# Attention row maxima routed through a DRAM scratch, and score-slot prefilling extended across half and step boundaries

A Trainium2 kernel in raw Bass, reviewed for correctness before it was run.

## The reference

~~~python
import numpy as np
import jax
import jax.numpy as jnp
def _softmax(x, axis=-1):
    return jax.nn.softmax(x, axis=axis)
def _gelu(x):
    return jax.nn.gelu(x, approximate=True)
def _silu(x):
    return jax.nn.silu(x)
def _sigmoid(x):
    return jax.nn.sigmoid(x)
def _layernorm(x, axis=-1, eps=1e-05):
    m = jnp.mean(x, axis=axis, keepdims=True)
    v = jnp.var(x, axis=axis, keepdims=True)
    return (x - m) / jnp.sqrt(v + eps)
def _scatter_add(tgt, idx, src, axis=0):
    return tgt.at[idx].add(src)
def _segment_sum(src, seg, n):
    return jax.ops.segment_sum(src, seg, n)
kernel_name = 'mk_lm_tower_d1_tok_ids512_r4_483175'
def setup_inputs(seed: int=0):
    np.random.seed(seed)
    _w = jnp.asarray
    def _rec_inputs():
        import jax
        import jax.numpy as jnp
        _rk = jax.random.key(seed)
        x = jax.random.randint(jax.random.fold_in(_rk, 1), (2, 1024), 0, 125, jnp.int32)
        return x
    x = _rec_inputs()
    def _L0_tok_setup():
        import jax, jax.numpy as jnp
        import numpy as np
        VOCAB = 125
        DIM = 128
        CONTEXT = 2
        GROUPS = DIM // 4
        key = jax.random.key(seed)
        k1, k2, k3 = jax.random.split(key, 3)
        y = jax.random.randint(k1, (64, 512), 0, VOCAB, dtype=jnp.int64)
        emb_table = jax.random.normal(k2, (VOCAB, DIM), dtype=jnp.float32)
        conv_w = jax.random.normal(k3, (DIM, DIM // GROUPS, CONTEXT), dtype=jnp.float32) * 0.1
        return {'y': y, 'emb_table': emb_table, 'conv_w': conv_w}
    _L0_tok_all = _L0_tok_setup()
    _L0_tok_in = {k: v for k, v in _L0_tok_all.items() if k in ('emb_table', 'conv_w')}
    del _L0_tok_all
    def _L0_attn_setup():
        import jax, jax.numpy as jnp
        import numpy as np
        DIM = 128
        HEADS = 8
        DIM_HEAD = 64
        INNER = HEADS * DIM_HEAD
        key = jax.random.key(seed)
        kx, kq, kk, kv, ko = jax.random.split(key, 5)
        x = jax.random.normal(kx, (2, 1024, DIM), dtype=jnp.float32)
        lim = float(np.sqrt(6.0 / (DIM + INNER)))
        Wq = jax.random.uniform(kq, (INNER, DIM), minval=-lim, maxval=lim, dtype=jnp.float32)
        Wk = jax.random.uniform(kk, (INNER, DIM), minval=-lim, maxval=lim, dtype=jnp.float32)
        Wv = jax.random.uniform(kv, (INNER, DIM), minval=-lim, maxval=lim, dtype=jnp.float32) * 0.67
        lim_o = float(np.sqrt(6.0 / (INNER + DIM)))
        Wo = jax.random.uniform(ko, (DIM, INNER), minval=-lim_o, maxval=lim_o, dtype=jnp.float32) * 0.67
        return {'x': x, 'Wq': Wq, 'Wk': Wk, 'Wv': Wv, 'Wo': Wo}
    _L0_attn_all = _L0_attn_setup()
    _L0_attn_in = {k: v for k, v in _L0_attn_all.items() if k in ('Wq', 'Wk', 'Wv', 'Wo')}
    del _L0_attn_all
    def _L0_ffn_setup():
        import jax, jax.numpy as jnp
        import numpy as np
        MICRO_BATCHES = 2
        TOP_K = 2
        D = 128
        E = 8
        B, S = (8, 2048)
        key = jax.random.key(seed)
        ks = jax.random.split(key, 12)
        s = 0.02
        return {'x': jax.random.normal(ks[0], (B, S, D), dtype=jnp.float32), 'ln_g': jnp.ones((D,), jnp.float32), 'ln_b': jnp.zeros((D,), jnp.float32), 'attn_w': jax.random.normal(ks[1], (D, D), jnp.float32) * s, 'attn_b': jnp.zeros((D,), jnp.float32), 'gate_w': jax.random.normal(ks[2], (E, D), jnp.float32) * s, 'fc1_w': jax.random.normal(ks[3], (E, 4 * D, D), jnp.float32) * s, 'fc1_b': jnp.zeros((E, 4 * D), jnp.float32), 'fc2_w': jax.random.normal(ks[4], (E, D, 4 * D), jnp.float32) * s, 'fc2_b': jnp.zeros((E, D), jnp.float32), 'next_w': jax.random.normal(ks[5], (D, D), jnp.float32) * s, 'next_b': jnp.zeros((D,), jnp.float32)}
    _L0_ffn_all = _L0_ffn_setup()
    _L0_ffn_in = {k: v for k, v in _L0_ffn_all.items() if k in ('ln_g', 'ln_b', 'attn_w', 'attn_b', 'gate_w', 'fc1_w', 'fc1_b', 'fc2_w', 'fc2_b', 'next_w', 'next_b')}
    del _L0_ffn_all
    return {'x': x, 'L0_tok_emb_table': _L0_tok_in['emb_table'], 'L0_tok_conv_w': _L0_tok_in['conv_w'], 'L0_attn_Wq': _L0_attn_in['Wq'], 'L0_attn_Wk': _L0_attn_in['Wk'], 'L0_attn_Wv': _L0_attn_in['Wv'], 'L0_attn_Wo': _L0_attn_in['Wo'], 'L0_ffn_ln_g': _L0_ffn_in['ln_g'], 'L0_ffn_ln_b': _L0_ffn_in['ln_b'], 'L0_ffn_attn_w': _L0_ffn_in['attn_w'], 'L0_ffn_attn_b': _L0_ffn_in['attn_b'], 'L0_ffn_gate_w': _L0_ffn_in['gate_w'], 'L0_ffn_fc1_w': _L0_ffn_in['fc1_w'], 'L0_ffn_fc1_b': _L0_ffn_in['fc1_b'], 'L0_ffn_fc2_w': _L0_ffn_in['fc2_w'], 'L0_ffn_fc2_b': _L0_ffn_in['fc2_b'], 'L0_ffn_next_w': _L0_ffn_in['next_w'], 'L0_ffn_next_b': _L0_ffn_in['next_b']}
def reference(x, L0_tok_emb_table, L0_tok_conv_w, L0_attn_Wq, L0_attn_Wk, L0_attn_Wv, L0_attn_Wo, L0_ffn_ln_g, L0_ffn_ln_b, L0_ffn_attn_w, L0_ffn_attn_b, L0_ffn_gate_w, L0_ffn_fc1_w, L0_ffn_fc1_b, L0_ffn_fc2_w, L0_ffn_fc2_b, L0_ffn_next_w, L0_ffn_next_b):
    import jax
    import jax.numpy as jnp
    def _L0_tok_ref(y, emb_table, conv_w):
        import jax, jax.numpy as jnp
        import numpy as np
        VOCAB = 125
        DIM = 128
        CONTEXT = 2
        GROUPS = DIM // 4
        mask = y >= 0
        emb = emb_table[jnp.clip(y, 0)] * mask[..., None].astype(emb_table.dtype)
        x = jnp.transpose(emb, (0, 2, 1))
        x = jnp.pad(x, ((0, 0), (0, 0), (CONTEXT - 1, 0)))
        out = jax.lax.conv_general_dilated(x, conv_w, window_strides=(1,), padding='VALID', dimension_numbers=('NCH', 'OIH', 'NCH'), feature_group_count=GROUPS)
        out = jnp.transpose(out, (0, 2, 1))
        return jax.nn.relu(out)
    def _L0_attn_ref(x, Wq, Wk, Wv, Wo):
        import jax, jax.numpy as jnp
        import numpy as np
        DIM = 128
        HEADS = 8
        DIM_HEAD = 64
        INNER = HEADS * DIM_HEAD
        scale = DIM_HEAD ** (-0.5)
        b, n, _ = x.shape
        def proj(W):
            t = jnp.einsum('bnc,ec->bne', x, W)
            return t.reshape(b, n, HEADS, DIM_HEAD).transpose(0, 2, 1, 3)
        q, k, v = (proj(Wq), proj(Wk), proj(Wv))
        dots = jnp.einsum('bhqd,bhkd->bhqk', q, k) * scale
        attn = jax.nn.softmax(dots, axis=-1)
        out = jnp.einsum('bhqk,bhkd->bhqd', attn, v)
        out = out.transpose(0, 2, 1, 3).reshape(b, n, INNER)
        out = jnp.einsum('bne,ce->bnc', out, Wo)
        return out + x
    def _L0_ffn_ref(x, ln_g, ln_b, attn_w, attn_b, gate_w, fc1_w, fc1_b, fc2_w, fc2_b, next_w, next_b):
        import jax, jax.numpy as jnp
        import numpy as np
        MICRO_BATCHES = 2
        TOP_K = 2
        D = 128
        E = 8
        B, S = (8, 2048)
        b, s, d = x.shape
        xf = x.reshape(b * s, d)
        mu = jnp.mean(xf, axis=-1, keepdims=True)
        var = jnp.var(xf, axis=-1, keepdims=True)
        normed = (xf - mu) / jnp.sqrt(var + 1e-05) * ln_g + ln_b
        x_attn = normed @ attn_w.T + attn_b + xf
        logits = x_attn @ gate_w.T
        _scores, _indices = jax.lax.top_k(logits, TOP_K)
        e = fc1_w.shape[0]
        t = b * s // (MICRO_BATCHES * e)
        tok = x_attn.reshape(MICRO_BATCHES, e, t, d)
        h = jnp.einsum('meti,ehi->meth', tok, fc1_w) + fc1_b[None, :, None, :]
        h = jax.nn.gelu(h, approximate=False)
        y = jnp.einsum('meth,edh->metd', h, fc2_w) + fc2_b[None, :, None, :]
        yf = y.reshape(b * s, d)
        out = jax.nn.gelu(yf @ next_w.T + next_b, approximate=False)
        return out.reshape(b, s, d)
    h = _L0_tok_ref(x, L0_tok_emb_table, L0_tok_conv_w)
    h = h + _L0_attn_ref(_layernorm(h, axis=-1), L0_attn_Wq, L0_attn_Wk, L0_attn_Wv, L0_attn_Wo)
    h = h + _L0_ffn_ref(_layernorm(h, axis=-1), L0_ffn_ln_g, L0_ffn_ln_b, L0_ffn_attn_w, L0_ffn_attn_b, L0_ffn_gate_w, L0_ffn_fc1_w, L0_ffn_fc1_b, L0_ffn_fc2_w, L0_ffn_fc2_b, L0_ffn_next_w, L0_ffn_next_b)
    return h
_drawn_inputs = setup_inputs
def setup_inputs(seed=0):
    import zlib
    import numpy as np
    out = dict(_drawn_inputs(seed))
    spreads = {'L0_ffn_ln_g': (1.0, 0.6),
     'L0_ffn_ln_b': (0.0, 0.8),
     'L0_ffn_attn_b': (0.0, 0.8),
     'L0_ffn_fc1_b': (0.0, 0.8),
     'L0_ffn_fc2_b': (0.0, 0.8),
     'L0_ffn_next_b': (0.0, 0.8)}
    factors = {'L0_attn_Wq': 3.886,
     'L0_attn_Wk': 3.827,
     'L0_ffn_attn_w': 8.0,
     'L0_ffn_fc1_w': 8.0,
     'L0_ffn_fc2_w': 8.0,
     'L0_ffn_next_w': 5.117}
    for name, (base, spread) in spreads.items():
        noise = np.random.default_rng([zlib.crc32(name.encode()), seed]).standard_normal(out[name].shape)
        drawn = base * np.exp(spread * noise) if base else spread * noise
        out[name] = jnp.asarray(drawn.astype(out[name].dtype))
    for name, factor in factors.items():
        out[name] = (out[name] * factor).astype(out[name].dtype)
    return out
~~~

## The kernel before

This version passed the check below.

Parts that the change does not touch are left out, as marked.

~~~python
from contextlib import ExitStack
import concourse.bass as bass
from concourse import mybir
F32 = mybir.dt.float32
F32R = mybir.dt.float32r
I32 = mybir.dt.int32
ALU = mybir.AluOpType
ACT = mybir.ActivationFunctionType
AX = mybir.AxisListType
C = 128
B, S = 2, 1024
HEADS, D = 8, 64
PAIRS = HEADS // 2
STEPS = B * PAIRS
CHUNK = 128
NCH = B * S // CHUNK
KCH = S // CHUNK
GROUP = 4
NG = NCH // GROUP
E, HID = 8, 512
HC = HID // 128
DUOS = B * E // 2
TAPS = 2
EPS = 1e-5
SCALE = float(D) ** -0.5
BANK = 512
SLOTS = 3
UNITS = 2 * KCH
PARTS = KCH
TILES = KCH
CONV_BANK = (0, 1, 6, 7)
MAXES = [(v, qc, keys) for v in range(STEPS) for qc in range(KCH) for keys in range(2)]
AHEAD = 12
ROW_COUNT = 16 * 2 * GROUP
WARM_START = 7
IDS_BANK = (4, 5, 6, 7)
VOCAB_ROWS = 128
EARLY_EXPERTS, LATE_EXPERTS = range(4), range(4, E)
LATE_FEATURES = ("features",)
PROLOGUE = ([("k", 0), ("q", 0)] + [("max", *m) for m in MAXES[:6]] + [LATE_FEATURES]
            + [("max", *m) for m in MAXES[6:AHEAD]])
VALUES_BEHIND = {("q", 0): (0, 1), ("max", *MAXES[2]): (2, 3, 4, 5), ("max", *MAXES[5]): (6, 7),
                 ("max", *MAXES[7]): (8, 9, 10, 11), ("max", *MAXES[10]): (12, 13, 14, 15)}
EXP_TABLE_BEHIND = ("max", *MAXES[6])
FFN_ITEMS = {(STEPS - 1, 0): [("wo",)], (STEPS - 1, 3): [("nt",)], (STEPS - 1, 5): [("xa",)], (STEPS - 1, 6): [("last den", 0)]}
PREFILLED = (2, 4, 6)
UNFILLED = ((0, 2, 0), (STEPS - 1, 4, 0), (STEPS - 1, 4, 1))
def units_of(s, part):
    return [(s, 2 * (part % 4) + i, part // 4) for i in range(2)]
def beside_values(s, part):
    items = []
    if part == 0 and s + 1 < STEPS:
        items += [("k", s + 1), ("q", s + 1)]
    if part == 3 and s > 0:
        items.append(("den", s - 1))
    return items + FFN_ITEMS.get((s, part), [])
def part_items(s, part):
    maxes = [("max", *m) for m in MAXES[AHEAD + 2 * (s * PARTS + part):][:2]]
    items = maxes[:1]
    items += [("exp", *u) for u in units_of(s, part)] + maxes[1:]
    beside = beside_values(s, part)
    items += beside
    if part % 4 < 3:
        items.append(("fill", *units_of(s, part + 1)[0]))
    if s > 0 or part > 0:
        items += [("pv", *u) for u in units_of(*divmod(s * PARTS + part - 1, PARTS))]
    if part == 0 and s > 0:
        items.append(("o", s - 1, 1))
    if part == 4:
        items += [("o", s, 0)] * (s + 1 < STEPS) + [("inv", s - 1)] * (s > 0)
    if s == STEPS - 1 and part in (1, 2, 3):
        items.append(("norms", part))
    return items
def step_items(s):
    items = [item for part in range(PARTS) for item in part_items(s, part)]
    if s == STEPS - 1:
        items += [("join",)] + [("pv", *u) for u in units_of(s, PARTS - 1)] + [("hidden",), ("last den", 1)]
    return items
NO_SLOT = ("join", "hidden", "pv", "o", "inv", "norms", "fill")
def numbered(items, first):
    n = first
    for item in items:
        if item[0] in NO_SLOT:
            yield item, None
        else:
            yield item, n
            n += 1
STEP_ITEMS = [step_items(s) for s in range(STEPS)]
FIRST = [len(PROLOGUE)]
for items_of_step in STEP_ITEMS:
    FIRST.append(FIRST[-1] + len([i for i in items_of_step if i[0] not in NO_SLOT]))
ALL_ITEMS = PROLOGUE + [i for items_of_step in STEP_ITEMS for i in items_of_step if i[0] not in NO_SLOT]
FIRST_SLOT, LATE_SLOT, SUMS_SLOT = ((FIRST[-1] - 3 + i) % SLOTS for i in range(3))
def unit(s, kc, half):
    return s * UNITS + half * KCH + kc
WHOLE_SLOT = ("exp", "max", "k", "q")
FILLED = [item[1:] for n, item in enumerate(ALL_ITEMS)
          if item[0] == "exp" and item[2] in PREFILLED and item[1:] not in UNFILLED and ALL_ITEMS[n - SLOTS][0] in WHOLE_SLOT]
def filled_up_to(turn):
    return len([u for u in FILLED if 2 * u[0] + u[2] <= turn])
def tile_added(s, kc):
    return s // 2 * (KCH - 1) + (kc - 1 if kc > 1 else kc + 1)
def sums_made(s, half):
    return s // 2 * (KCH - 1) + (KCH - 3 if (s, half) == (STEPS - 1, 1) else KCH - 1)
def build(nc, x, tables, w_in, wo_in, small_in, next_b, fc_in, out):
    VOCAB = VOCAB_ROWS
    with ExitStack() as ctx:
        def sem(name):
            return ctx.enter_context(nc.semaphore(name))
        def sb(name, shape, dt=F32, scope=ctx):
            return scope.enter_context(nc.sbuf_tensor(name, shape, dt))
        slots = [ctx.enter_context(nc.psum_tensor(f"slot{i}", [128, 2 * BANK], F32)) for i in range(SLOTS)]
        acc_o = ctx.enter_context(nc.psum_tensor("acc_o", [128, 2 * BANK], F32))
        def bank(k):
            t = slots[k // 2] if k < 2 * SLOTS else acc_o
            return t[:, (k % 2) * BANK:(k % 2 + 1) * BANK]
        ident = sb("ident", [128, 128])
        ones = sb("ones", [128, D])
# ... lines 119 to 139 left out
        with ExitStack() as att:
# ... lines 141 to 146 left out
            def operands(p, scope):
                return [sb(f"{name}{p}", [128, S], F32R, scope) for name in ("q_round", "q_rest", "k_round", "k_rest", "max_rows_of")]
            probs = [sb(f"probs{i}", [128, 2, BANK], F32, att) for i in range(TILES)]
            half_maxes = sb("half_maxes", [128, 2, KCH, 2], F32, att)
            maxes = sb("maxes", [128, 2, KCH], F32R, att)
            max_planes = [sb(f"max_plane{i}", [128, 2 * BANK], F32, att) for i in range(2)]
            minus_rows = sb("minus_rows", [128, CHUNK], F32R, att)
            odd_operands = operands(1, att)
            with ExitStack() as early:
                xR = sb("xR", [C, B * S], F32R, early)
                xL = sb("xL", [C, B * S], F32R, early)
                q_round, q_rest, k_round, k_rest, max_rows_of = zip(operands(0, early), odd_operands)
                wR = sb("wR", [C, 2, PAIRS, 2 * D], F32R, early)
                wL = sb("wL", [C, 2, PAIRS, 2 * D], F32R, early)
# ... lines 161 to 166 left out
        hidT = [wide[i].rearrange("p (e r n) -> p e r n", e=2, r=HC) for i in range(2)]
        yT = [wide[2][:, i * 2 * CHUNK:(i + 1) * 2 * CHUNK] for i in range(2)]
        z_pre = [wide[2][:, (i + 2) * 2 * CHUNK:(i + 3) * 2 * CHUNK].rearrange("p (e c) -> p e c", e=2) for i in range(2)]
        z_act = [wide[3][:, i * 2 * CHUNK:(i + 1) * 2 * CHUNK].rearrange("p (e c) -> p e c", e=2) for i in range(2)]
        out_sb = [wide[3][:, (i + 2) * 2 * CHUNK:(i + 3) * 2 * CHUNK].rearrange("p (e c) -> p e c", e=2) for i in range(2)]
        flat = attn_out[:, :, :].rearrange("p s n -> p (s n)")
        h0 = flat[:, 0:NCH * C].rearrange("p (t c) -> p t c", c=C)
        x1 = flat[:, NCH * C:2 * NCH * C].rearrange("p (t c) -> p t c", c=C)
        PAD = 2 * NCH * C
        onehot = flat[:, PAD:PAD + B * (S + 1)].rearrange("p (b n) -> p b n", b=B)
        ids_rows = residual[0:NG, 0:GROUP, :].rearrange("p t c -> p (t c)")
        ids_whole, row_select = xL[0:NG, 0:BANK], xL[0:NG, BANK:BANK + NG]
        vflat = v_all[:, :, :, :].rearrange("p s k d -> p (s k d)")
# ... lines 180 to 182 left out
        def expert(e):
            return fc_early[:, e] if e in EARLY_EXPERTS else fc_late[:, e - LATE_EXPERTS[0]]
        fc1_b_col = small[:, 2 * C:2 * C + E * HC]
        fc2_b_col = small[:, 2 * C + 32:2 * C + 40]
# ... lines 187 to 206 left out
        maxed = sem("maxed")
        max_joined = sem("max_joined")
        rows_loaded = sem("rows_loaded")
        rows_stored, plane_loaded, filled_in = sem("rows_stored"), sem("plane_loaded"), sem("filled_in")
        summed = [[sem(f"summed_{p}_{half}") for half in ("low", "high")] for p in ("even", "odd")]
        den_copied = sem("den_copied")
# ... lines 213 to 230 left out
        def release(item):
            kind = item[0]
            if kind == "exp":
                return exped, unit(*item[1:]) + 1
            if kind in "qk":
                return split, 2 * item[1] + (1 if kind == "k" else 2)
            if kind == "max":
                return maxed, MAXES.index(item[1:]) + 1
            if kind == "features":
                return x_rest, NG
            if kind == "wo":
                return h1_made, 2
            if kind == "nt":
                return normT_made, 1
            if kind == "xa":
                return xa_made, 2
            return (inverted, STEPS + item[1]) if kind == "last den" else (den_copied, item[1] + 1)
        def head_rows(h):
            return slice(h * D, (h + 1) * D)
        last_pair = sums[STEPS % 2][0]
        duo_slots, late_slot = (slots[FIRST_SLOT], slots[SUMS_SLOT]), slots[LATE_SLOT]
        rows_dram = nc.dram_tensor("rows_scratch", [2, 2, BANK], F32, kind="Internal").ap()
        inv_dram = nc.dram_tensor("inv_scratch", [128, 2 * S // 128], F32, kind="Internal").ap()
        out_d = out.rearrange("b (j e p) c -> b j p e c", e=2, p=CHUNK)
        block = ctx.enter_context(nc.Block())
        @block.sync
        def _(sp):
            sp.dma_start(ids_rows.bitcast(I32), x.rearrange("b (g n) -> (b g) n", g=NG // B)).then_inc(ids_loaded, 16)
            sp.wait_ge(w_loaded, 48)
            sp.dma_start(small[:, :], small_in).then_inc(small_loaded, 16)
            sp.dma_start(next_b_row[:, :], next_b.rearrange("(a c) -> a c", a=1).partition_broadcast(128)
                         .rearrange("p a c -> p (a c)")).then_inc(small_loaded, 16)
            sp.dma_start(woT[:, :, :], wo_in).then_inc(wo_loaded, 16)
            def spread(s):
                sp.wait_ge(den_copied, s + 1)
                sp.dma_start(den_flat[:, :], den_sb[0:128:32, :]).then_inc(den_spread, 16)
                sp.wait_ge(inverted, s + 1)
                sp.dma_start(inv_dram[:, :], inv_flat[:, :]).then_inc(inv_stored, 16)
                sp.wait_ge(inv_stored, s * 16 + 16)
                if s > 0:
                    sp.wait_ge(normalised, s)
                for h in range(2):
                    sp.dma_start(inv_sb[h * D:(h + 1) * D, :],
                                 inv_dram[h * 64:(h + 1) * 64, :].rearrange("(a p) n -> a (p n)", a=1)
                                 .partition_broadcast(D).rearrange("p a n -> p (a n)")).then_inc(inv_loaded, 16)
            def max_rows(v, half):
                i = 2 * v + half
                if i > 0:
                    sp.wait_ge(max_joined, GROUP + i)
                if i > 0:
                    sp.wait_ge(rows_loaded, ROW_COUNT * i)
                for c in range(GROUP):
                    qc = half * GROUP + c
                    if i == 0:
                        sp.wait_ge(max_joined, c + 1)
                    for h in range(2):
                        sp.dma_start(max_rows_of[v % 2][h * D:h * D + 1, qc * CHUNK:(qc + 1) * CHUNK].bitcast(F32),
                                     maxes[:, h, qc:qc + 1].bitcast(F32)).then_inc(rows_loaded, 16)
                sp.wait_ge(rows_loaded, ROW_COUNT * (i + 1))
                if i > 1:
                    sp.wait_ge(plane_loaded, 16 * (i - 1))
                sp.dma_start(rows_dram[half], max_rows_of[v % 2][0:128:D, half * BANK:(half + 1) * BANK].bitcast(F32)).then_inc(rows_stored, 16)
                sp.wait_ge(rows_stored, 16 * i + 16)
                if i > 1:
                    sp.wait_ge(filled_in, filled_up_to(i - 2))
                sp.dma_start(max_planes[half][:, :], rows_dram[half:half + 1].rearrange("a h n -> a (h n)").partition_broadcast(128)
                             .rearrange("p a n -> p (a n)")).then_inc(plane_loaded, 16)
            def load_experts(which, loaded):
                for e in which:
                    sp.dma_start(expert(e), fc_in[e]).then_inc(loaded, 16)
            sp.wait_ge(pads_made, 1)
            max_rows(0, 0)
            early, late = list(EARLY_EXPERTS), list(LATE_EXPERTS)
            for s in range(STEPS):
                max_rows(s, 1)
                if s > 0:
                    spread(s - 1)
                if s + 1 < STEPS:
                    max_rows(s + 1, 0)
                if s == PAIRS:
                    sp.wait_ge(pv_done, unit(PAIRS, 0, 0))
                if s in (PAIRS, PAIRS + 1):
                    load_experts(early[s % PAIRS * 2:][:2], fc_loaded[0])
                elif s == STEPS - 2:
                    sp.wait_ge(split, 2 * STEPS)
                    load_experts(late[:2], fc_loaded[1])
            load_experts(late[2:], fc_loaded[1])
            for d in range(DUOS):
                if d < DUOS - 1:
                    sp.wait_ge(out_made, d + 1)
                else:
                    sp.wait_ge(last_out_made, 1)
                sp.dma_start(out_d[d // (DUOS // B), d % (DUOS // B)], out_sb[d % 2]).then_inc(out_stored[d % 2], 16)
            for stored in out_stored:
                sp.wait_ge(stored, 16 * DUOS // 2)
        @block.tensor
        def _(pe):
            def keep_warm(count, to):
                for _ in range(count):
                    pe.matmul(to[:, 0:128], ident[:, :], ident[:, :], start=True, stop=True)
            pe.wait_ge(consts_made, 1)
            keep_warm(WARM_START, bank(2))
            pe.wait_ge(ids_made, 1)
            for g in range(NG):
                pe.matmul(bank(IDS_BANK[g]), row_select[:, g:g + 1].broadcast_to([NG, 128]), ids_whole,
                          start=True, stop=True).then_inc(ids_spread, 1)
            pe.wait_ge(tables_loaded, 16)
            pe.matmul(bank(3)[:, 0:TAPS * C], embT, convT, start=True, stop=True).then_inc(folded_ready, 1)
            def conv(b):
                for g in range(b * NG // B, (b + 1) * NG // B):
                    pe.wait_ge(onehot_made, (g + 2) if b == 0 else NG + 1)
                    for j in range(GROUP):
                        c0 = (g * GROUP + j) * CHUNK - b * S
                        for t in range(TAPS):
                            last = pe.matmul(bank(CONV_BANK[g])[:, j * C:(j + 1) * C], onehot[:, b, c0 + t:c0 + t + CHUNK],
                                             folded[:, t * C:(t + 1) * C], start=(t == 0), stop=(t == TAPS - 1))
                    last.then_inc(conv_filled, 1)
# ... lines 348 to 350 left out
            def x_to_features(g, to):
                for j in range(GROUP):
                    last = pe.transpose(to[:, j * CHUNK:(j + 1) * CHUNK], x1[:, g * GROUP + j, :], ident[:, :])
                return last
            def values(t):
                if t == 0:
# ... lines 357 to 360 left out
                if t >= 2:
                    pe.wait_ge(v_sb, t - 1)
                rows = slice(t * CHUNK, (t + 1) * CHUNK)
                for i, (xs, ws) in enumerate(((xR, wvR), (xL, wvR), (xR, wvL))):
                    last = pe.matmul(bank(6 + t % 2), xs[:, rows], ws[:, :], start=(i == 0), stop=(i == 2))
                last.then_inc(v_filled, 1)
            for g in range(NG // B):
                pe.wait_ge(x_normed, GROUP * (g + 1))
                x_to_features(g, bank(CONV_BANK[g])).then_inc(xt_filled, 1)
            def prep_item(item, slot):
# ... lines 371 to 374 left out
                if kind in "qk":
                    w = "qk".index(kind)
                    for half in range(2):
                        if v == 0 and kind == "k":
                            pe.wait_ge(x_rest, half + 1)
                        cols = slice(v // PAIRS * S + half * BANK, v // PAIRS * S + (half + 1) * BANK)
# ... lines 381 to 383 left out
                elif kind == "features":
                    pe.wait_ge(x_late_normed, 1)
                    for g in range(NG // B, NG):
                        last = x_to_features(g, slot[:, g % (NG // B) * BANK:(g % (NG // B) + 1) * BANK])
                else:
                    _, _, qc, half = item
                    if qc == 0 and half == 0:
                        pe.wait_ge(rounded, 2 * v + 2)
                    for h in range(2):
                        last = pe.matmul(slot[:, h * BANK:(h + 1) * BANK],
                                         q_round[p][head_rows(h), qc * CHUNK:(qc + 1) * CHUNK],
                                         k_round[p][head_rows(h), half * BANK:(half + 1) * BANK], start=True, stop=True)
                last.then_inc(filled, 1)
            def wo_half(b, half, slot):
                for j in range(half * GROUP, (half + 1) * GROUP):
                    for r in range(PAIRS):
                        last = pe.matmul(slot[:, j * C:(j + 1) * C], attn_out[:, b * PAIRS + r, j * CHUNK:(j + 1) * CHUNK],
                                         woT[:, r, :], start=(r == 0), stop=(r == PAIRS - 1))
                return last
            def norm_transposed(b, slot):
                pe.wait_ge(n2_made, KCH * (b + 1))
                for j in range(KCH):
                    last = pe.transpose(slot[:, j * CHUNK:(j + 1) * CHUNK], normed2[:, j, :], ident[:, :])
                return last
            def xa_half(b, half, slot):
                cols = slice(half * BANK, (half + 1) * BANK)
                if half == 0:
                    pe.wait_ge(normT_made, b + 1)
                    pe.wait_ge(n1_made, KCH * (b + 1))
                pe.matmul(slot[:, cols], attn_wT, normT[:, cols], start=True, stop=False, skip_group_check=True)
                for j in range(half * GROUP, (half + 1) * GROUP):
                    last = pe.matmul(slot[:, j * CHUNK:(j + 1) * CHUNK], h1n[:, j, :], ident[:, :],
                                     start=False, stop=True, skip_group_check=True)
                return last
            def ffn_item(item, slot):
                kind = item[0]
                if kind == "wo":
                    pe.wait_ge(normalised, PAIRS)
                    pe.wait_ge(wo_loaded, 16)
                    wo_half(0, 0, slot)
                    last = wo_half(0, 1, slot)
                elif kind == "nt":
                    last = norm_transposed(0, slot)
                else:
                    pe.wait_ge(small_loaded, 32)
                    xa_half(0, 0, slot)
                    last = xa_half(0, 1, slot)
                last.then_inc(filled, 1)
            def scores(item, slot):
                _, s, kc, half = item
                p, keys, cols = s % 2, slice(kc * CHUNK, (kc + 1) * CHUNK), slice(half * BANK, (half + 1) * BANK)
                if kc == 0 and half == 0:
                    pe.wait_ge(split, 2 * s + 2)
                terms = [(k_round[p], q_round[p]), (k_round[p], q_rest[p]), (k_rest[p], q_round[p])]
                ahead = item[1:] in FILLED
                if not ahead:
                    terms.append((minus_rows, max_rows_of[p]))
                for i, (ks, qs) in enumerate(terms):
                    if i == 3 and kc == 0:
                        pe.wait_ge(rows_loaded, ROW_COUNT * (2 * s + half + 1))
                    for h in range(2):
                        stationary = ks[head_rows(h), :] if i == 3 else ks[head_rows(h), keys]
                        last = pe.matmul(slot[:, h * BANK:(h + 1) * BANK], stationary, qs[head_rows(h), cols],
                                         start=(i == 0 and not ahead), stop=(i == len(terms) - 1), skip_group_check=ahead)
                last.then_inc(filled, 1)
            def weigh_values(item):
                _, s, kc, half = item
                cols = slice(half * BANK, (half + 1) * BANK)
                pe.wait_ge(exped, unit(s, kc, half) + 1)
                if kc == 0 and s > 0:
                    pe.wait_ge(o_copied, 2 * s - 1 + half)
                for h in range(2):
                    last = pe.matmul(acc_o[head_rows(h), cols], v_all[:, s, kc, head_rows(h)],
                                     probs[unit(s, kc, half) % TILES][:, h, :], start=(kc == 0), stop=(kc == KCH - 1))
                last.then_inc(pv_done, 1)
            def denominators(s, slot):
                for half in range(2):
                    pe.wait_ge(summed[s % 2][half], sums_made(s, half))
                for half in range(2):
                    for h in range(2):
                        quad = 32 * (2 * h + half)
                        last = pe.matmul(slot[quad:quad + 32, 0:BANK], ones[:, 0:32], sums[s % 2][half][:, h, :], start=True, stop=True)
                last.then_inc(filled, 1)
            def last_denominators(half, slot):
                s = STEPS - 1
                parts = [sums[s % 2][half]]
                pe.wait_ge(summed[s % 2][half], sums_made(s, half))
                if half == 1:
                    pe.wait_ge(joined, 1)
                    parts.append(last_pair)
                for h in range(2):
                    for i, part in enumerate(parts):
                        last = pe.matmul(slot[head_rows(h), 0:BANK], ones[:, :], part[:, h, :],
                                         start=(i == 0), stop=(i == len(parts) - 1))
                last.then_inc(filled, 1)
            def hidden(d):
# ... lines 480 to 491 left out
                for i in range(2):
                    b, e = d // (DUOS // B), d % (DUOS // B) * 2 + i
                    toks = slice(b * S + e * CHUNK, b * S + (e + 1) * CHUNK)
                    for r in range(HC):
                        last = pe.matmul(slot[:, i, r], expert(e)[:, 0, r, :], xaT[:, toks], start=True, stop=True)
                last.then_inc(hid_filled, 1)
            def second(d):
# ... lines 499 to 501 left out
                for i in range(2):
                    e = d % (DUOS // B) * 2 + i
                    o = (d % 2) * BANK + i * CHUNK
                    for r in range(HC):
                        last = pe.matmul(acc_o[:, o:o + CHUNK], expert(e)[:, 1, r, :], hidT[d % 2][:, i, r, :],
                                         start=(r == 0), stop=(r == HC - 1))
                last.then_inc(y_filled, 1)
            def third(d):
                pe.wait_ge(y_made, d + 1)
                for i in range(2):
                    o = (d % 2) * BANK + 2 * CHUNK + i * C
                    last = pe.matmul(acc_o[:, o:o + C], yT[d % 2][:, i * CHUNK:(i + 1) * CHUNK], next_wT,
                                     start=True, stop=True)
                last.then_inc(z_filled, 1)
            for n, item in enumerate(PROLOGUE):
# ... lines 517 to 524 left out
            for s in range(STEPS):
                for item, n in numbered(STEP_ITEMS[s], FIRST[s]):
# ... lines 527 to 532 left out
                    slot = slots[n % SLOTS]
                    if item[0] == "exp" and item[1:] in FILLED:
                        pe.wait_ge(filled_in, FILLED.index(item[1:]) + 1)
                    else:
                        pe.wait_ge(*release(ALL_ITEMS[n - SLOTS]))
                    if item[0] == "exp":
# ... lines 539 to 543 left out
                    elif item[0] in ("wo", "nt", "xa"):
                        ffn_item(item, slot)
                    else:
                        prep_item(item, slot)
            def late_wo(half):
# ... lines 549 to 573 left out
        def _(act):
# ... lines 575 to 585 left out
            def x_sqrt(g):
                own = slice(g * GROUP % KCH, g * GROUP % KCH + GROUP)
                act.wait_ge(x_aggr, GROUP * (g + 1))
                act.activation(std[:, 0, own], mv[:, own, 1], ACT.Sqrt, bias=eps[:, 0:1]).then_inc(x_std, 1)
            act.wait_ge(w_loaded, 48)
# ... lines 591 to 602 left out
            def act_item(item, n):
# ... lines 604 to 618 left out
                elif kind in "qk":
                    act.wait_ge(filled, n + 1)
                    act.copy((q_round if kind == "q" else k_round)[item[1] % 2][:, :], slot[:, :]).then_inc(rounded, 1)
                elif kind == "den":
                    act.wait_ge(filled, n + 1)
# ... lines 624 to 649 left out
            def value_copy(t):
                b, kc = divmod(t, KCH)
                act.wait_ge(v_filled, t + 1)
                act.copy(v_all[:, b * PAIRS:(b + 1) * PAIRS, kc, :],
                         bank(6 + t % 2).rearrange("p (r d) -> p r d", r=PAIRS)).then_inc(v_sb, 1)
            def fill(unit_item):
                _, s, kc, half = unit_item
                n = ALL_ITEMS.index(("exp", s, kc, half))
# ... lines 658 to 675 left out
            for s in range(STEPS):
                for item, n in numbered(STEP_ITEMS[s], FIRST[s]):
                    if item[0] == "fill" and item[1:] in FILLED:
                        fill(item)
                    elif item[0] == "o":
                        o_copy(item[1], item[2])
# ... lines 682 to 728 left out
        def _(dve):
# ... lines 730 to 747 left out
            def x_statistics(g):
                if g == NG // B:
                    dve.wait_ge(x_normed, KCH)
                dve.wait_ge(h0_made, g + 1)
                chunks = range(g * GROUP, (g + 1) * GROUP)
                for t in chunks:
                    dve.bn_stats(stats[:, t % KCH, :], h0[:, t, :]).then_inc(x_stats, 1)
# ... lines 755 to 757 left out
            def x_inverse(g):
                own = slice(g * GROUP % KCH, g * GROUP % KCH + GROUP)
                dve.wait_ge(x_std, g + 1)
                dve.reciprocal(rstd[:, 0, own], std[:, 0, own]).then_inc(x_rstd, 1)
            def x_normalise(g):
                dve.wait_ge(x_rstd, g + 1)
                for t in range(g * GROUP, (g + 1) * GROUP):
                    dve.tensor_scalar(x1[:, t, :], h0[:, t, :], mv[:, t, 0:1], rstd[:, 0, t:t + 1],
                                      ALU.subtract, ALU.mult).then_inc(x_normed, 1)
            def x_rests(g, source):
                dve.wait_ge(x_rounded, g + 1)
                dve.tensor_tensor(xL[:, g * BANK:(g + 1) * BANK], source,
                                  xR[:, g * BANK:(g + 1) * BANK].bitcast(F32), ALU.subtract).then_inc(x_rest, 1)
            def weight_rests(w):
                dve.wait_ge(weights_sb, 2 - w)
                dve.tensor_tensor(wL[:, w, :, :], raw_w[:, w],
                                  wR[:, w, :, :].bitcast(F32), ALU.subtract).then_inc(w_rest, 1)
            def dve_item(item, n):
                kind, slot = item[0], slots[n % SLOTS]
                if kind == "features":
                    for g in range(NG // B, NG):
                        x_rests(g, slot[:, g % (NG // B) * BANK:(g % (NG // B) + 1) * BANK])
                elif kind in "qk":
                    v = item[1]
                    whole, rest = (q_round, q_rest) if kind == "q" else (k_round, k_rest)
                    dve.wait_ge(rounded, 2 * v + (1 if kind == "k" else 2))
                    dve.tensor_tensor(rest[v % 2][:, :], slot[:, :], whole[v % 2][:, :].bitcast(F32),
                                      ALU.subtract).then_inc(split, 1)
                elif kind == "max":
                    _, v, qc, keys = item
                    dve.wait_ge(filled, n + 1)
                    dve.reduce_max(half_maxes[:, :, qc, keys], slot[:, :].rearrange("p (h n) -> p h n", h=2),
                                   AX.X).then_inc(maxed, 1)
                    own, turn = slice(qc - GROUP + 1, qc + 1), 2 * v + qc // GROUP
                    if turn == 0:
                        own = slice(qc, qc + 1)
                    if keys == 1 and (turn == 0 or qc % GROUP == GROUP - 1):
                        dve.wait_ge(maxed, MAXES.index(item[1:]) + 1)
                        if turn > 1:
                            dve.wait_ge(rows_loaded, ROW_COUNT * (turn - 1))
                        dve.reduce_max(maxes[:, :, own], half_maxes[:, :, own, :], AX.X).then_inc(max_joined, 1)
                elif kind == "wo":
                    dve.wait_ge(filled, n + 1)
                    for half in range(2):
                        add_and_stats(0, half, slot)
                elif kind == "last den":
                    half = item[1]
                    cols = slice(half * BANK, (half + 1) * BANK)
                    dve.wait_ge(filled, n + 1)
                    dve.reciprocal(attn_out[:, STEPS - 1, cols], slot[:, 0:BANK]).then_inc(inverted, 1)
                    dve.wait_ge(inverted, STEPS + half)
                    dve.wait_ge(pv_done, unit(STEPS - 1, KCH - 1, half) + 1)
                    dve.tensor_tensor(attn_out[:, STEPS - 1, cols], acc_o[:, cols], attn_out[:, STEPS - 1, cols],
                                      ALU.mult).then_inc(last_normalised, 1)
            def join_last_pair():
                dve.wait_ge(den_copied, STEPS - 1)
                dve.wait_ge(exped, unit(STEPS - 1, KCH - 1, 1) + 1)
                dve.tensor_tensor(last_pair[:, :, :], probs[KCH - 2][:, :, :], probs[KCH - 1][:, :, :], ALU.add).then_inc(joined, 1)
            def invert(s):
                dve.wait_ge(den_spread, s * 16 + 16)
                dve.reciprocal(inv_flat[:, :], den_flat[:, :]).then_inc(inverted, 1)
            def add_and_stats(b, half, slot):
                own = range(half * GROUP, (half + 1) * GROUP)
                chunks = slice(b * KCH + half * GROUP, b * KCH + (half + 1) * GROUP)
                if b == 0 and half == 0:
                    dve.wait_ge(residual_made, NG)
                if b == 1 and half == 0:
                    dve.wait_ge(n1_made, KCH)
                dve.tensor_tensor(residual[:, chunks, :], slot[:, half * BANK:(half + 1) * BANK]
                                  .rearrange("p (t c) -> p t c", c=C), residual[:, chunks, :], ALU.add).then_inc(h1_made, 1)
                dve.wait_ge(h1_made, 2 * b + half + 1)
                for j in own:
                    dve.bn_stats(stats[:, j, :], residual[:, b * KCH + j, :]).then_inc(ln_stats, 1)
# ... lines 831 to 876 left out
            def y_bias(d):
# ... lines 878 to 881 left out
                dve.tensor_tensor(yT[d % 2].rearrange("c (e n) -> c e n", e=2),
                                  acc_o[:, (d % 2) * BANK:(d % 2) * BANK + 2 * CHUNK].rearrange("c (e n) -> c e n", e=2),
                                  fc2_b_col[:, e:e + 2].unsqueeze(2).broadcast_to([C, 2, CHUNK]), ALU.add).then_inc(y_made, 1)
            def z_bias(d):
                dve.wait_ge(z_filled, d + 1)
                if d >= 2:
                    dve.wait_ge(z_made, d - 1)
                dve.tensor_tensor(z_pre[d % 2],
                                  acc_o[:, (d % 2) * BANK + 2 * CHUNK:(d % 2 + 1) * BANK].rearrange("p (e c) -> p e c", e=2),
                                  next_b_row[:, :].unsqueeze(1).broadcast_to([128, 2, C]), ALU.add).then_inc(z_biased, 1)
            def late_add_and_stats(half):
# ... lines 893 to 916 left out
        def _(pool):
# ... lines 918 to 922 left out
            pool.wait_ge(zeroed, 1)
            pool.affine_select(out=ident[:, :], in_=ident[:, :], compare_op=ALU.not_equal, fill=1.0, base=0,
                               pattern=[[-1, 128]], channel_multiplier=1).then_inc(consts_made, 1)
            pool.memset(minus_rows[:, :].bitcast(F32), 0.0).then_inc(zeroed, 1)
# ... lines 927 to 982 left out
_OUT = ((2, 1024, 128), "float32")
# ... lines 984 to 1005 left out
def kernel(**inputs):
# ... lines 1007 to 1011 left out
    for name, a in laid_out(inputs).items():
        arrays[f"in_{name}"] = a
        args.append(nc.dram_tensor(f"in_{name}", a.shape, mybir.dt.from_np(a.dtype), kind="ExternalInput").ap())
    args.append(nc.dram_tensor("out_h", _OUT[0], mybir.dt.from_np(np.dtype(_OUT[1])), kind="ExternalOutput").ap())
# ... lines 1016 to 1019 left out
~~~

## The change

The change replaces eight small SBUF-to-SBUF row copies per turn with a few direct stores of `maxes` into `rows_dram`. Both the `max_rows_of` rows and the broadcast `max_planes` are then loaded from that scratch. It also prefills the slot of the first unit of each half except `(0, 0, 0)` with the negated maxima, so that `kc == 0` needs no fourth matmul term there. Semaphore thresholds move from `ROW_COUNT` to 16 per turn for loads and `rows_out(turn)` for stores.

~~~diff
--- before.py
+++ after.py
@@ -30,9 +30,10 @@
 TILES = KCH
 CONV_BANK = (0, 1, 6, 7)
 MAXES = [(v, qc, keys) for v in range(STEPS) for qc in range(KCH) for keys in range(2)]
 AHEAD = 12
-ROW_COUNT = 16 * 2 * GROUP
+def rows_out(turn):
+    return 16 * (GROUP + 2 * turn)
 WARM_START = 7
 IDS_BANK = (4, 5, 6, 7)
 VOCAB_ROWS = 128
 EARLY_EXPERTS, LATE_EXPERTS = range(4), range(4, E)
@@ -42,10 +43,10 @@
 VALUES_BEHIND = {("q", 0): (0, 1), ("max", *MAXES[2]): (2, 3, 4, 5), ("max", *MAXES[5]): (6, 7),
                  ("max", *MAXES[7]): (8, 9, 10, 11), ("max", *MAXES[10]): (12, 13, 14, 15)}
 EXP_TABLE_BEHIND = ("max", *MAXES[6])
 FFN_ITEMS = {(STEPS - 1, 0): [("wo",)], (STEPS - 1, 3): [("nt",)], (STEPS - 1, 5): [("xa",)], (STEPS - 1, 6): [("last den", 0)]}
-PREFILLED = (2, 4, 6)
-UNFILLED = ((0, 2, 0), (STEPS - 1, 4, 0), (STEPS - 1, 4, 1))
+PREFILLED = (0, 2, 4, 6)
+UNFILLED = ((0, 0, 0), (0, 2, 0), (STEPS - 1, 4, 0), (STEPS - 1, 4, 1))
 def units_of(s, part):
     return [(s, 2 * (part % 4) + i, part // 4) for i in range(2)]
 def beside_values(s, part):
     items = []
@@ -59,10 +60,10 @@
     items = maxes[:1]
     items += [("exp", *u) for u in units_of(s, part)] + maxes[1:]
     beside = beside_values(s, part)
     items += beside
-    if part % 4 < 3:
-        items.append(("fill", *units_of(s, part + 1)[0]))
+    if (s, part) != (STEPS - 1, PARTS - 1):
+        items.append(("fill", *units_of(*divmod(s * PARTS + part + 1, PARTS))[0]))
     if s > 0 or part > 0:
         items += [("pv", *u) for u in units_of(*divmod(s * PARTS + part - 1, PARTS))]
     if part == 0 and s > 0:
         items.append(("o", s - 1, 1))
@@ -275,23 +276,23 @@
                                  .partition_broadcast(D).rearrange("p a n -> p (a n)")).then_inc(inv_loaded, 16)
             def max_rows(v, half):
                 i = 2 * v + half
                 if i > 0:
-                    sp.wait_ge(max_joined, GROUP + i)
-                if i > 0:
-                    sp.wait_ge(rows_loaded, ROW_COUNT * i)
-                for c in range(GROUP):
-                    qc = half * GROUP + c
-                    if i == 0:
-                        sp.wait_ge(max_joined, c + 1)
-                    for h in range(2):
-                        sp.dma_start(max_rows_of[v % 2][h * D:h * D + 1, qc * CHUNK:(qc + 1) * CHUNK].bitcast(F32),
-                                     maxes[:, h, qc:qc + 1].bitcast(F32)).then_inc(rows_loaded, 16)
-                sp.wait_ge(rows_loaded, ROW_COUNT * (i + 1))
+                    sp.wait_ge(rows_loaded, 16 * i)
                 if i > 1:
                     sp.wait_ge(plane_loaded, 16 * (i - 1))
-                sp.dma_start(rows_dram[half], max_rows_of[v % 2][0:128:D, half * BANK:(half + 1) * BANK].bitcast(F32)).then_inc(rows_stored, 16)
-                sp.wait_ge(rows_stored, 16 * i + 16)
+                if i == 0:
+                    for c in range(GROUP):
+                        sp.wait_ge(max_joined, c + 1)
+                        sp.dma_start(rows_dram[half, :, c * CHUNK:(c + 1) * CHUNK].rearrange("h p -> p h"),
+                                     maxes[:, :, c].bitcast(F32), allow_slow_non_contiguous=True).then_inc(rows_stored, 16)
+                else:
+                    sp.wait_ge(max_joined, GROUP + i)
+                    for h in range(2):
+                        sp.dma_start(rows_dram[half, h].rearrange("(c p) -> p c", p=CHUNK),
+                                     maxes[:, h, half * GROUP:(half + 1) * GROUP].bitcast(F32), allow_slow_non_contiguous=True).then_inc(rows_stored, 16)
+                sp.wait_ge(rows_stored, rows_out(i))
+                sp.dma_start(max_rows_of[v % 2][0:128:D, half * BANK:(half + 1) * BANK].bitcast(F32), rows_dram[half]).then_inc(rows_loaded, 16)
                 if i > 1:
                     sp.wait_ge(filled_in, filled_up_to(i - 2))
                 sp.dma_start(max_planes[half][:, :], rows_dram[half:half + 1].rearrange("a h n -> a (h n)").partition_broadcast(128)
                              .rearrange("p a n -> p (a n)")).then_inc(plane_loaded, 16)
@@ -438,10 +439,10 @@
                 ahead = item[1:] in FILLED
                 if not ahead:
                     terms.append((minus_rows, max_rows_of[p]))
                 for i, (ks, qs) in enumerate(terms):
-                    if i == 3 and kc == 0:
-                        pe.wait_ge(rows_loaded, ROW_COUNT * (2 * s + half + 1))
+                    if i == 3 and kc < 2:
+                        pe.wait_ge(rows_loaded, 16 * (2 * s + half + 1))
                     for h in range(2):
                         stationary = ks[head_rows(h), :] if i == 3 else ks[head_rows(h), keys]
                         last = pe.matmul(slot[:, h * BANK:(h + 1) * BANK], stationary, qs[head_rows(h), cols],
                                          start=(i == 0 and not ahead), stop=(i == len(terms) - 1), skip_group_check=ahead)
@@ -793,9 +794,9 @@
                         own = slice(qc, qc + 1)
                     if keys == 1 and (turn == 0 or qc % GROUP == GROUP - 1):
                         dve.wait_ge(maxed, MAXES.index(item[1:]) + 1)
                         if turn > 1:
-                            dve.wait_ge(rows_loaded, ROW_COUNT * (turn - 1))
+                            dve.wait_ge(rows_stored, rows_out(turn - 2))
                         dve.reduce_max(maxes[:, :, own], half_maxes[:, :, own, :], AX.X).then_inc(max_joined, 1)
                 elif kind == "wo":
                     dve.wait_ge(filled, n + 1)
                     for half in range(2):
~~~

## The check

The check is the build for the chip, then a run in the instruction-level simulator with its race detector on. The run must end, and the outputs must be finite and agree with the reference within bounds. The ways it can end:

A. it passes
B. a data race: two accesses to the same memory (SBUF, PSUM or DRAM) that nothing orders, a PSUM bank conflict among them
C. a semaphore race: a wait that different increments can meet, or an increment or clear that is not ordered with a wait and can change what the wait sees
D. deadlock or hang: instructions wait on each other for ever, whether the build finds the cycle, the simulator stops, or the run times out
E. NaN or inf turns up in an output or on the way
F. wrong values: finite, but they differ from the reference by more than the check allows
G. a read of memory that was never written or still holds another tile's data, or an access out of bounds
H. the build refuses the kernel: no space, an operand or instruction that the hardware rules do not allow, or a check of the builder such as low-precision accumulation
I. the chip stops the program with an error

## The review, before the run

**Store counts.** Turn 0 issues four DMAs on `rows_stored` (64 = `rows_out(0)`). Every later turn issues two (96, 128, ...), so `16 * (GROUP + 2 * turn)` matches. SP waits for the full count before the next turn's stores, so no store wait can be met by a later turn.

**Load counts.** There is one load per turn. `sp.wait_ge(rows_loaded, 16 * i)` precedes turn i, so PE's `16 * (2 * s + half + 1)` is unambiguous.

**Scratch layout.** `rows_dram[half, h, c*128+p]` receives `maxes[p, h, half*4+c]` in both branches. Turn 0 stores [128, 2] and later turns [128, 4], and the shapes agree. All 2×512 values are written before either load, which follows `rows_stored, rows_out(i)`.

**Reuse of `rows_dram[half]`.** Turn i overwrites what turn i-2 loaded. It waits for `rows_loaded >= 16*i` and `plane_loaded >= 16*(i-1)`, which cover both readers.

**Reuse of `maxes`.** For `turn > 1`, DVE waits for `rows_out(turn - 2)`, exactly the stores that read this half. In turn 0, DVE writes column c+1 while DMA reads column c. Those bytes are disjoint, and the old version did the same.

**Reuse of `max_rows_of`.** The load of turn 2v follows `max_joined`, reached at part 5 of step v-1. PE has then issued every score of step v-2. `pads_made` still precedes the first load.

**PE waits.** Among filled units only `kc` 0, 2, 4, 6 occur, so `kc == 1` always runs the fourth term. `kc < 2` places the rows wait there and on the unfilled (0,0,0). Later unfilled units such as (0,2,0) and (7,2,1) follow that wait in PE order.

**New fills, slot state.** The item three slots before (s,0,0) is `exp` (s-1,7,1). Before (s,0,1) with 0<s<7 it is the second max of part 3, since `den` shifts the list. Before (0,0,1) it is `exp`. Before (7,0,1) the list is e0, e1, den, nt, so it is e1. Each wrote both banks with `start=True`, so the written bits are set. The Trainium skill's PSUM page says a non-first matmul then adds onto ScalarE's data.

**New fills, order and planes.** Fill items follow unit order, which equals `FILLED` order. `FILLED.index(...) + 1` and `filled_up_to` both recompute from `PREFILLED`. The unshown body of `fill` must wait on its plane for any `kc`. It already had to for (0,4,0), the first filled unit of turn 0, so a wait tied to `kc == 2` is unlikely.

**Deadlock.** Plane 2(s+1) needs max 16(s+1)+7, at part 5 of step s; the fill is in part 7. Plane 2s+1 needs max 16s+15, at part 1; the fill is in part 3. Plane i waits for fills of turn i-2, finished by part 2 or part 6. `spread(s-1)` needs `den` in part 3 and `inv` in part 4 of step s. ACT's next slot item is the same unit's exp, which already depended on this turn's rows. No cycle appears.

**Least trusted place.** The `plane_loaded` wait now stands before the `max_joined` wait. By the joins alone, planes 0 and 1 could both be outstanding at turn 2, because (0,0,0) and (0,2,0) are unfilled and turn 1's join does not prove plane 0 landed. The Trainium skill's DMA page warns about two in-flight DMAs sharing one semaphore. However, ACT's fill of (0,4,0) presumably had the same exposure in the accepted version. Turn 1's stores are also queued behind plane 0 and waited for. From turn 3 on, the join of turn i-1 implies plane i-2 was consumed.

**Build.** The element-strided stores carry `allow_slow_non_contiguous=True`. They make at most 512 four-byte runs, far below any descriptor limit. The keyword and any unseen use of `ROW_COUNT` cannot be checked here.

**Numerics.** The same rounded maxima are subtracted, only earlier in the sum.

Chances: A 80%, B 4%, C 6%, D 3%, E 1%, F 2%, G 1%, H 3%, I 0%.

Forecast: A

## The result

The version passed the check. It also gave the right result on a Trainium2 chip.

## An earlier try

An earlier version of this change failed with a semaphore race:

~~~text
SemaphoreRace: SP (I-86) waits for semaphore $143 rows_loaded >= 32, which can be met by SP (I-73) (incremented it to 32) and also by SP (I-81) (incremented it to 48): on hardware the wait may pass after either.
~~~

From that version to this one:

~~~diff
--- before.py
+++ after.py
@@ -270,20 +270,21 @@
                 sp.wait_ge(inv_stored, s * 16 + 16)
                 if s > 0:
                     sp.wait_ge(normalised, s)
                 for h in range(2):
                     sp.dma_start(inv_sb[h * D:(h + 1) * D, :],
                                  inv_dram[h * 64:(h + 1) * 64, :].rearrange("(a p) n -> a (p n)", a=1)
                                  .partition_broadcast(D).rearrange("p a n -> p (a n)")).then_inc(inv_loaded, 16)
             def max_rows(v, half):
                 i = 2 * v + half
+                if i > 0:
+                    sp.wait_ge(rows_loaded, 16 * i)
                 if i > 1:
-                    sp.wait_ge(rows_loaded, 16 * (i - 1))
                     sp.wait_ge(plane_loaded, 16 * (i - 1))
                 if i == 0:
                     for c in range(GROUP):
                         sp.wait_ge(max_joined, c + 1)
                         sp.dma_start(rows_dram[half, :, c * CHUNK:(c + 1) * CHUNK].rearrange("h p -> p h"),
                                      maxes[:, :, c].bitcast(F32), allow_slow_non_contiguous=True).then_inc(rows_stored, 16)
                 else:
                     sp.wait_ge(max_joined, GROUP + i)
                     for h in range(2):
@@ -433,19 +434,19 @@
                 _, s, kc, half = item
                 p, keys, cols = s % 2, slice(kc * CHUNK, (kc + 1) * CHUNK), slice(half * BANK, (half + 1) * BANK)
                 if kc == 0 and half == 0:
                     pe.wait_ge(split, 2 * s + 2)
                 terms = [(k_round[p], q_round[p]), (k_round[p], q_rest[p]), (k_rest[p], q_round[p])]
                 ahead = item[1:] in FILLED
                 if not ahead:
                     terms.append((minus_rows, max_rows_of[p]))
                 for i, (ks, qs) in enumerate(terms):
-                    if i == 3 and kc == 0:
+                    if i == 3 and kc < 2:
                         pe.wait_ge(rows_loaded, 16 * (2 * s + half + 1))
                     for h in range(2):
                         stationary = ks[head_rows(h), :] if i == 3 else ks[head_rows(h), keys]
                         last = pe.matmul(slot[:, h * BANK:(h + 1) * BANK], stationary, qs[head_rows(h), cols],
                                          start=(i == 0 and not ahead), stop=(i == len(terms) - 1), skip_group_check=ahead)
                 last.then_inc(filled, 1)
             def weigh_values(item):
                 _, s, kc, half = item
                 cols = slice(half * BANK, (half + 1) * BANK)
~~~

## Why

**Loads on `rows_loaded`.** The earlier try decides this place. Each turn now raises the semaphore by 16 once, so turns 0, 1 and 2 take it to 16, 32 and 48. In the earlier try, SP at turn i waited only for `16 * (i - 1)`, and only for i > 1. At turn 3 that is 32, while the load of turn 2 had already been issued. The tool named exactly that: `rows_loaded >= 32` could be met by the increment to 32 or the one to 48.

The same shape at turn 2 (wait for 16, loads 0 and 1 issued) was not what the tool reported. The code explains why. PE waits for 16 at the unfilled unit (0,0,0), and `MAXES[15]` comes later in PE's order. Turn 1's join needs that max, so load 0 had landed before load 1 was issued. From (0,0,1) on, the `kc == 0` units are filled and have no fourth term. The test `kc == 0` in that try therefore never waited again, and the chain was gone.

The passing version restores order on SP itself: `sp.wait_ge(rows_loaded, 16 * i)` comes before anything of turn i. At most one load is then outstanding.

**PE's read of `max_rows_of`.** `if i == 3 and kc < 2` puts the wait on (0,0,0) and on every `kc == 1`, which is never prefilled. Later unfilled units, such as (7,2,1) behind `nt`, follow that wait in PE's order. Under the earlier test, PE's fourth-term reads after (0,0,0) would have had no wait of their own on the load. The earlier try stopped at the semaphore race and does not show this one; the second slip alone was not run.

**Store before load in DRAM.** `sp.wait_ge(rows_stored, rows_out(i))` stands between the stores and both loads. The counts are 64, 96, 128 and so on: four stores in turn 0, two in each later turn. The old threshold on this semaphore, `16 * i + 16`, could have been met at turn 0 before all four stores had landed (not run).

**Reuse of `maxes`.** DVE waits for `rows_out(turn - 2)` on `rows_stored`. In the printed lines the stores are now the only readers of `maxes`, so this is the right semaphore.

**Prefilled first units.** The item three slots before each new filled unit is an `exp` or a `max`, both whole-slot writers. Examples are `exp` (s-1,7,1) before (s,0,0), and the second max of part 3 before (s,0,1) for 0 < s < 7. The fill's values are then added to, as the Trainium skill's page "PSUM — Partial Sum Buffer" states for set bits.

`UNFILLED` needs `(0, 0, 0)`. Its earlier slot holder is a max, so it would otherwise enter `FILLED`, yet no `fill` item for it exists. PE would wait there for `filled_in >= 1`. ACT, in item order, meets that unit's exp before its first fill, so neither would move (not run).

**What is not settled.** At turn 2, SP waits for `plane_loaded >= 16` after issuing planes 0 and 1. In the printed lines, turn 1's stores are queued behind plane 0 on SP and waited for in full before plane 1 is issued. The check accepted it. The old version had the same wait value, but behind turn 2's `max_joined` wait, whose max follows PE's wait for the fill of (0,4,0). From turn 3 on there is a chain: the fill of a half's first unit waits for its plane, PE waits for the fill, and the next join's max follows in PE's order. The body of `fill` is left out, so its part in that chain is inferred.

## On a chip

The Trainium skill's page "DMA: Bandwidth & Descriptors" says engines finish independently and that short transfers are done as read-modify-write. A simulator pass alone therefore does not show that the four-byte strided stores and the plane loads behave under real timing. The version also gave the right result on a Trainium2 chip, which covers the timings of that run only.

## The review in hindsight

The forecast was right. The deciding step was "`sp.wait_ge(rows_loaded, 16 * i)` precedes turn i, so PE's `16 * (2 * s + half + 1)` is unambiguous". The earlier try failed on a weaker form of exactly that wait. The note that "`kc < 2` places the rows wait there" covered the other line that separates the two versions.

There is one weak ground. For `plane_loaded` at turn 2, the review offered two grounds, and "Turn 1's stores are also queued behind plane 0 and waited for" is the one that holds. Position in SP's queue does not by itself prove completion, but here the stores behind plane 0 are also waited for in full before plane 1 is issued. "presumably had the same exposure in the accepted version" was a ground for ACT's fill, but it does not carry over to SP's wait: in the old code that wait has the same value and stands behind turn 2's `max_joined` wait. That argument gives no ordering chain for SP's wait.

## What to carry to other kernels

When work is moved off a path, look for waits that move with it: a consumer's wait may have been the only thing separating two increments of a semaphore. For each wait on a DMA semaphore, list the transfers that may have been issued by that point; if one beyond the awaited count is among them and an awaited one is not otherwise known to have landed, the wait is ambiguous, even when both come from one queue. Check whether the issuer waits for the previous transfer's full count before issuing the next. When the first item of a group is exempted from a read, check that a wait still stands at or before the first item that does it.
